# A change to a kernel

A Trainium2 kernel in raw Bass. Each change is traced through the code before it is run; then its result is given, and at the end why.

## The inputs

The reference program's inputs, by name, type and shape:

~~~text
x: float32 [4, 512, 512]
ctx_2048: float32 [4, 64, 512]
mask_BxS2_ik0: int32 [4, 64]
g_xattn: float32 [1]
g_ffn: float32 [1]
L0_xattn_Wq: float32 [512, 512]
L0_xattn_bq: float32 [512]
L0_xattn_Wk: float32 [512, 512]
L0_xattn_bk: float32 [512]
L0_xattn_Wv: float32 [512, 512]
L0_xattn_bv: float32 [512]
L0_xattn_Wo: float32 [512, 512]
L0_xattn_bo: float32 [512]
L0_xattn_ln_gamma: float32 [512]
L0_xattn_ln_beta: float32 [512]
L0_xattn_residual_scale: float32 []
L0_ffn_gate_weight: float32 [8, 512]
L0_ffn_gate_up_proj: float32 [8, 2048, 512]
L0_ffn_down_proj: float32 [8, 512, 1024]
~~~

## The kernel

This version passes the check below. Parts that the changes do not touch are left out, as marked.

~~~python
import concourse.bass as bass
from concourse import mybir
from contextlib import ExitStack
ALU = mybir.AluOpType
ACT = mybir.ActivationFunctionType
AX = mybir.AxisListType
F32 = mybir.dt.float32
F32R = mybir.dt.float32r
I32 = mybir.dt.int32
F16 = mybir.dt.float16
P = 128
H = 512
KC = H // P
NB = 4
S = 512
TT = S // P
NT = NB * TT
TOK = NB * S
T = 64
CT = (NB + 1) * T
NH, HD = 16, 32
PAIRS = NH // 2
E = 8
I = 1024
TOPK = 2
GU = 4
DH = 2
PW = 4 * 512
IC = I // P
MAXT = TOK * TOPK // P + E - 1
V_ORDER = (3, 0, 1, 2)
SLOTT = MAXT + 1
EPS = 1e-5
INV_SCALE = float(HD) ** -0.5
CLIP = 50.0 / INV_SCALE
NEG_BIG = -3.0e38
HW = H + E
def flamingo_gated_block(nc, x, ctx_t, mask, w_attn, b_cols, b_rows, gates, gate_t, w_exp, out):
    st = ExitStack()
    with st:
        def sb(name, shape, dt=F32, scope=st):
            return scope.enter_context(nc.sbuf_tensor(name, shape, dt))
        def sem(name):
            return st.enter_context(nc.semaphore(name))
        bank = [st.enter_context(nc.psum_tensor(f"bank{i}", [P, 512], F32)) for i in range(8)]
        h_dram = nc.dram_tensor("h_rows", [TOK + P, HW], F32).ap()
# ... lines 47 to 181 left out
        def f32(ap):
            return ap.bitcast(F32)
# ... lines 184 to 188 left out
        ln_bias, ln_stats, ln_mean, ln_var, ln_rstd, hs_done = (sem(n) for n in
            ("ln_bias", "ln_stats", "ln_mean", "ln_var", "ln_rstd", "hs_done"))
        xt_tr, xt_h, xt_l = sem("xt_transposed"), sem("xt_hi_done"), sem("xt_lo_done")
        c_h, c_l, kv_mm, kv_sb, k_h, k_l, v_h, v_l = (sem(n) for n in
            ("context_hi", "context_lo", "kv_product", "kv_biased", "k_hi_placed", "k_lo_placed",
# ... lines 194 to 203 left out
        hstats, hmean, hvar, hrstd, h_done = (sem(n) for n in ("h_stats", "h_mean", "h_var", "h_rstd", "h_done"))
        h_tr, h_ev, lg_mm, lg_done = (sem(n) for n in ("h_transposed", "h_evacuated", "logits_product", "logits_done"))
        x1_store, h_store, pad_store = sem("x1_stored"), sem("h_stored"), sem("pad_rows_stored")
        rt, rt_pool, rt_act, rt_pe = (sem(n) for n in ("routing_vector", "routing_pool", "routing_act", "routing_product"))
# ... lines 208 to 217 left out
        def product3(eng, psum, a_hi, a_lo, b_hi, b_lo, n=KC, first=True, last=True):
            for k in range(n):
                for j, (a, b) in enumerate(((a_hi, b_hi), (a_hi, b_lo), (a_lo, b_hi))):
                    mm = eng.matmul(psum, a(k), b(k), start=(first and k == 0 and j == 0),
                                    stop=(last and k == n - 1 and j == 2))
            return mm
        weight_halves = ((wk_hi[:, :, :], wk_lo[:, :, :]), (wv_hi[:, :, :], wv_lo[:, :, :]),
                         (w_hi[:, 0, :, :], w_lo[:, 0, :, :]), (w_hi[:, 1, :, :], w_lo[:, 1, :, :]))
        def v_heads(n, q, g):
            v = v_all[g * T:g * T + T, bass.ds(n + 1 - g, 1), :].rearrange("p o (m a d) -> p (o m) a d", m=KC, a=4)
            return v[:, :, 2 * q + g, :]
        def plain(eng):
            eng.wait_ge(wload[0], 16)
        @block.sync
        def _(sp):
# ... lines 233 to 241 left out
            def stores(n):
                for t in range(TT):
                    sp.wait_ge(x1_done, n * TT + t + 1)
                    sp.dma_start(out_rows[n * TT + t], xr[:, t, :]).then_inc(x1_store, 16)
                    sp.wait_ge(h_done, n * TT + t + 1)
                    sp.dma_start(h_rows[n * TT + t], dh[:, t, :]).then_inc(h_store, 16)
            def batch(b, back, front):
                if front:
                    sp.wait_ge(hs_done, b * TT + TT)
                    sp.dma_start(xs[:, :, :], x_b[b + 1]).then_inc(xload, 16)
                if back:
                    stores(b - 1)
                sp.wait_ge(x1_store, (b + 1) * 16 * TT)
                sp.dma_start(xr[:, :, :], x_b[b]).then_inc(rload, 16)
# ... lines 256 to 268 left out
            sp.wait_ge(h_store, 16 * (NT + TT))
            sp.wait_ge(lg_done, TT + NT)
            for p in range(GU, GU + DH):
                sp.dma_start(raw[:, p, :], w_exp[0, p]).then_inc(raw_in[p], 16)
# ... lines 273 to 283 left out
        def _(pool):
# ... lines 285 to 302 left out
            def ln_inverse(n):
                pool.wait_ge(ln_var, n + 1)
                pool.tensor_tensor(rs_a[:, :], ve_a[:, :], mhalf[:, :], ALU.pow).then_inc(ln_rstd, 1)
                pool.wait_ge(ln_rstd, n + 1)
                pool.tensor_tensor(nm_a[:, :], mn_a[:, :], rs_a[:, :], ALU.mult).then_inc(ln_bias, 1)
            def o_low(n, m):
                pool.wait_ge(o_h, n * KC + m + 1)
                pool.tensor_tensor(o_lo[:, m, :], o_n[:, m % 2, :], f32(o_hi[:, m, :]), ALU.subtract).then_inc(o_l, 1)
            def add_beta(n, t):
                pool.wait_ge(rload, (n + 1) * 16)
                pool.tensor_tensor(xr[:, t, :], xr[:, t, :], rows[:, 3, :], ALU.add).then_inc(xb_done, 1)
            def inverse_delta(n, t):
                pool.wait_ge(dvar, n * TT + t + 1)
                pool.tensor_tensor(rs[:, t:t + 1], ve[:, t:t + 1], mhalf[:, 0:1], ALU.pow).then_inc(drstd, 1)
            def inverse_h(n, t):
                pool.wait_ge(hvar, n * TT + t + 1)
                pool.tensor_tensor(rsh[:, t:t + 1], veh[:, t:t + 1], mhalf[:, 0:1], ALU.pow).then_inc(hrstd, 1)
            def batch(b, back, front):
                for s in range(PAIRS + 1):
                    if s < PAIRS:
# ... lines 323 to 325 left out
                    if s == 0 and back:
                        for m in range(KC):
                            o_low(b - 1, m)
                    if s == 2 and front:
                        ln_inverse(b + 1)
                    if 2 <= s < 6 and back:
# ... lines 332 to 338 left out
            def pattern(ap, pat, base_, cm):
                pool.iota(ap, pattern=pat, base=base_, channel_multiplier=cm,
                          allow_small_or_imprecise_dtypes=True).then_inc(rt_pool, 1)
# ... lines 342 to 372 left out
            def gather():
                pool.indirect_dma_start(out=xg[:, 0:HW], out_offset=None, in_=h_dram[:, :],
                                        in_offset=bass.IndirectOffsetOnAxis(ap=g_idx[:, 0:1], axis=0)
                                        ).then_inc(gath, 16)
# ... lines 377 to 404 left out
        def _(dve):
            dve.sem_inc(hd_l, 2)
            dve.sem_inc(lg_done, TT)
            dve.wait_ge(crload, 16)
            dve.wait_ge(c_h, 1)
            dve.tensor_tensor(c_lo[:, :, :], c_raw[:, :, :], f32(c_hi[:, :, :]), ALU.subtract).then_inc(c_l, 1)
            def split_weight(w):
                hi, lo = (a.rearrange("p k n -> p (k n)") for a in weight_halves[w])
                dve.wait_ge(w_hi_done, w + 1)
                dve.tensor_tensor(lo, raw[:, w, :], f32(hi), ALU.subtract).then_inc(w_lo_done, 1)
# ... lines 415 to 430 left out
            def x_low(n, k):
                dve.wait_ge(xt_h, n * KC + k + 1)
                dve.tensor_tensor(xt_lo[:, k, :], bank[k % 2][:, :], f32(xt_hi[:, k, :]),
                                  ALU.subtract).then_inc(xt_l, 1)
            def q_low(n, m):
                dve.wait_ge(q_h, n * KC + m + 1)
                dve.scalar_tensor_tensor(out=q_lo[:, m, :], in0=bank[2 + m % 2][:, :], scalar=bcol[:, 0, m:m + 1],
                                         in1=f32(q_hi[:, m, :]), op0=ALU.add, op1=ALU.subtract).then_inc(q_l, 1)
            def k_low(n):
                for g in range(4):
                    r = slice(g * HD, g * HD + HD)
                    c = slice((g % 2) * T, (g % 2) * T + T)
                    dve.wait_ge(k_h, n * 4 + g + 1)
                    dve.tensor_tensor(kbd_lo[r, :, c], k_all[r, :, bass.ds(n * T, T)], f32(kbd_hi[r, :, c]),
                                      ALU.subtract).then_inc(k_l, 1)
            def v_low(n):
                for i in range(4):
                    q, g = i // 2, i % 2
                    r = slice(g * T, g * T + T)
                    dve.wait_ge(v_h, n * 4 + i + 1)
                    dve.tensor_tensor(vbd_lo[r, :, q, 2 * q + g, :], v_heads(n, q, g),
                                      f32(vbd_hi[r, :, q, 2 * q + g, :]), ALU.subtract).then_inc(v_l, 1)
            def invert_sums(n):
                dve.wait_ge(den_c, n + 1)
                dve.reciprocal(rden[:, :], den[:, :]).then_inc(den_r, 1)
                dve.wait_ge(den_r, n + 1)
                dve.tensor_scalar(r_hi[:, :], rden[:, :], 1.0, None, ALU.mult).then_inc(r_h, 1)
                dve.wait_ge(r_h, n + 1)
                dve.tensor_tensor(r_lo[:, :], rden[:, :], f32(r_hi[:, :]), ALU.subtract).then_inc(r_l, 1)
            def normalise(n, m):
                dve.wait_ge(r_mm, n * KC + m + 1)
                dve.wait_ge(o_ev, n * KC + m + 1)
                if m >= 2:
                    dve.wait_ge(o_l, n * KC + m - 1)
                dve.tensor_tensor(o_n[:, m % 2, :], bank[m % 2][:, :], o_un[:, m, :], ALU.mult).then_inc(o_nd, 1)
# ... lines 466 to 492 left out
            def normalised(n, t):
                dve.wait_ge(hrstd, n * TT + t + 1)
                dve.tensor_scalar(dh[:, t, :], xr[:, t, :], mvh[:, t, 0:1], rsh[:, t:t + 1],
                                  ALU.subtract, ALU.mult).then_inc(h_done, 1)
            def keep_logits(n, t):
                dve.wait_ge(lg_mm, n * TT + t + 1)
                dve.tensor_copy(logits[:, bass.ds(n * TT + t, 1), :],
                                bank[t % 2][:, 0:E].unsqueeze(1)).then_inc(lg_done, 1)
            def batch(b, back, front):
                for s in range(PAIRS + 1):
                    if s < PAIRS:
# ... lines 504 to 508 left out
                    if s == 0:
# ... lines 510 to 517 left out
                        q_low(b, 3)
                    if s in (1, 2) and front:
                        ln_statistics(b + 1, range(2 * s - 2, 2 * s))
                    if 4 <= s < 8 and back:
                        normalised(b - 1, s - 4)
                    if 3 <= s < 7 and back:
                        residual(b - 1, s - 3)
                    if s in (4, 5) and front:
                        x_low(b + 1, 2 * s - 8)
                        x_low(b + 1, 2 * s - 7)
                    if 2 <= s < 6 and back:
                        update(b - 1, s - 2)
                    if s in (6, 7) and front:
                        q_low(b + 1, s - 6)
                    if s >= 6 and back:
                        keep_logits(b - 1, s - 6)
                if front:
                    k_low(b + 1)
                if back:
# ... lines 537 to 555 left out
            def v_bias(i, places):
                dve.wait_ge(kv_mm, i + 2)
                for place in places:
                    dve.tensor_tensor(v_all[:, place, :], bank[2 + (place - 1) % NB][:, :], rows[:, 0, :],
                                      ALU.add).then_inc(kv_sb, 1)
# ... lines 561 to 593 left out
            def split_lo(dst, hi, p, done):
                dve.tensor_tensor(dst.rearrange("p k n -> p (k n)"), raw[:, p, :],
                                  f32(hi.rearrange("p k n -> p (k n)")), ALU.subtract).then_inc(done, 1)
            def first_gu(p):
                dve.wait_ge(gu_hi, p + 1)
                split_lo(g_lo[:, p, :, :], g_hi[:, p, :, :], p, gu_split)
            step = [0]
            def link(ins):
                step[0] += 1
                ins.then_inc(rt, 1)
                dve.wait_ge(rt, step[0])
            def bc(ap):
                return ap.to_broadcast(NE3)
            dve.wait_ge(rt_pool, 12)
            dve.wait_ge(lg_done, TT + NT)
            def choose(c, lg, m):
                link(dve.tensor_reduce(m[:, :, 0], lg, AX.X, ALU.max))
                link(dve.tensor_tensor(eq[:, :, :], lg, bc(m[:, :, :]), ALU.is_equal))
                link(dve.scalar_tensor_tensor(out=tmp3[:, :, :], in0=eq[:, :, :], scalar=-float(E),
                                              in1=iota_e[:, :, :], op0=ALU.mult, op1=ALU.add))
                link(dve.tensor_reduce(i1[:, :, 0], tmp3[:, :, :], AX.X, ALU.min))
                link(dve.tensor_tensor(oh[:, c, :, :], iota_e2[:, :, :], bc(i1[:, :, :]), ALU.is_equal))
            choose(0, logits[:, :, :], m1)
            link(dve.scalar_tensor_tensor(out=lg2[:, :, :], in0=oh[:, 0, :, :], scalar=NEG_BIG,
                                          in1=logits[:, :, :], op0=ALU.mult, op1=ALU.add))
            choose(1, lg2[:, :, :], m2)
            link(dve.tensor_tensor(wk[:, 1, :], m2[:, :, 0], m1[:, :, 0], ALU.subtract))
            diff_step[0] = step[0]
            dve.memset(sel[:, NT, :], 0.0)
            link(dve.tensor_tensor(sel[:, 0:NT, :], oh[:, 0, :, :], oh[:, 1, :, :], ALU.add))
            sel_step[0] = step[0]
            dve.wait_ge(rt_act, 1)
            link(dve.tensor_scalar(wden[:, :], wk[:, 1, :], 1.0, None, ALU.add))
            link(dve.reciprocal(wk[:, 0, :], wden[:, :]))
            link(dve.tensor_scalar(wk[:, 0, :], wk[:, 0, :], tg[:, 1:2], None, ALU.mult))
            link(dve.tensor_tensor(wk[:, 1, :], wk[:, 1, :], wk[:, 0, :], ALU.mult))
            link(dve.tensor_tensor(prod[:, :, :, :], oh[:, :, :, :], wk[:, :, :].unsqueeze(3).to_broadcast(NE4), ALU.mult))
            link(dve.tensor_tensor(cw[:, :, :], prod[:, 0, :, :], prod[:, 1, :, :], ALU.add))
            dve.sem_inc(cw_ready, 1)
            dve.wait_ge(rt_pe, 1)
            link(dve.tensor_tensor(prod[:, :, :, :], oh[:, :, :, :],
                                   bank[0][:, 0:NT * E].rearrange("p (t e) -> p t e", e=E).unsqueeze(1).to_broadcast(NE4),
                                   ALU.mult))
            link(dve.tensor_reduce(rank[:, :, :], prod[:, :, :, :], AX.X, ALU.add))
            link(dve.tensor_copy(rank_i[:, :, :], rank[:, :, :]))
            link(dve.tensor_scalar(place_i[:, :, :], rank_i[:, :, :], P - 1, None, ALU.bitwise_and))
            link(dve.tensor_copy(place_f[:, :, :], place_i[:, :, :]))
            link(dve.tensor_tensor(cmp_n[:, :, :], bank[0][:, NT * E:(NT + 1) * E].unsqueeze(2).to_broadcast([P, E, 16]),
                                   iota_n[:, :, :], ALU.is_gt))
            link(dve.tensor_reduce(tl[:, :, 0], cmp_n[:, :, :], AX.X, ALU.add))
            link(dve.tensor_scalar(tl[:, :, 0], tl[:, :, 0], 1.0, None, ALU.max))
            link(dve.tensor_tensor(trm[:, :, :], tri[:, :, :],
                                   tl[:, :, 0].unsqueeze(1).to_broadcast([P, E, E]), ALU.mult))
            link(dve.tensor_reduce(tend[:, :, 0], trm[:, :, :], AX.X, ALU.add))
            link(dve.tensor_tensor(base[:, :], tend[:, :, 0], tl[:, :, 0], ALU.subtract))
            link(dve.tensor_tensor(prod[:, :, :, :], oh[:, :, :, :],
                                   base[:, :].unsqueeze(1).unsqueeze(1).to_broadcast(NE4), ALU.mult))
            link(dve.tensor_reduce(base_f[:, :, :], prod[:, :, :, :], AX.X, ALU.add))
            link(dve.tensor_scalar(tile_i[:, :, :], rank_i[:, :, :], 7, None, ALU.logical_shift_right))
            link(dve.tensor_copy(tile_f[:, :, :], tile_i[:, :, :]))
            link(dve.tensor_tensor(tile_f[:, :, :], tile_f[:, :, :], base_f[:, :, :], ALU.add))
            for c in range(TOPK):
                link(dve.tensor_tensor(oh_tile[:, c, :, :], iota_tile[:, :].unsqueeze(1).to_broadcast([P, NT, SLOTT]),
                                       tile_f[:, c, :].unsqueeze(2).to_broadcast([P, NT, SLOTT]), ALU.is_equal))
                link(dve.tensor_tensor(tok_tile[:, c, :, :], oh_tile[:, c, :, :],
                                       tok1[:, :].unsqueeze(2).to_broadcast([P, NT, SLOTT]), ALU.mult))
                link(dve.tensor_tensor(oh_place[:, c, :, :], iota_p[:, :].unsqueeze(1).to_broadcast([P, NT, P]),
                                       place_f[:, c, :].unsqueeze(2).to_broadcast([P, NT, P]), ALU.is_equal))
                token_step[c] = step[0]
            dve.wait_ge(rt_pe, 2)
            link(dve.tensor_copy(tv[:, :], bank[2][:, 0:SLOTT]))
            link(dve.tensor_scalar(tz[:, :], tv[:, :], 0.0, pidx[:, 0:1], ALU.is_equal, ALU.mult))
            link(dve.scalar_tensor_tensor(out=tz[:, :], in0=tv[:, :], scalar=-1.0, in1=tz[:, :],
                                          op0=ALU.add, op1=ALU.add))
            link(dve.tensor_copy(slot_idx[:, :], tz[:, :]))
            dve.sem_inc(slots, 1)
            link(dve.tensor_tensor(ind[:, :, :], iota_tile[:, :].unsqueeze(1).to_broadcast([P, E, SLOTT]),
                                   tend[:, :, :].to_broadcast([P, E, SLOTT]), ALU.is_ge))
            link(dve.tensor_reduce(tabf[:, :, 0], ind[:, 0:E - 1, :].rearrange("p e n -> p n e"), AX.X, ALU.add))
            link(dve.memset(tabf[:, :, 1:4], 0.0))
            link(dve.tensor_tensor(tabf[:, 0:SLOTT - 1, 1], tabf[:, 1:SLOTT, 0], tabf[:, 0:SLOTT - 1, 0], ALU.subtract))
            link(dve.tensor_copy(tabf[:, 1:SLOTT, 2], tabf[:, 0:SLOTT - 1, 1]))
            link(dve.memset(tabf[:, 0:1, 2:3], 1.0))
            link(dve.tensor_copy(tile_tab[:, :, :], tabf[:, :, :]))
            link(dve.tensor_copy(n_tiles[:, 0:1], tend[:, E - 1, :]))
            dve.sem_inc(tables, 1)
            first_gu(0)
            dve.wait_ge(gt_h, 1)
            dve.tensor_tensor(gt_lo[:, :, :].rearrange("p k n -> p (k n)"), bank[6][:, :],
                              f32(gt_hi[:, :, :].rearrange("p k n -> p (k n)")), ALU.subtract).then_inc(gt_l, 1)
            first_gu(1)
            first_gu(2)
            first_gu(3)
            used = dve.value_load(n_tiles[0:1, 0:1], min_val=1, max_val=MAXT)
            with dve.Fori(0, used) as g:
                expert = dve.value_load(tile_tab[0:1, bass.ds(g, 1), 0:1].rearrange("p a b -> p (a b)"), min_val=0, max_val=E - 1)
                last = dve.value_load(tile_tab[0:1, bass.ds(g, 1), 1:2].rearrange("p a b -> p (a b)"), min_val=0, max_val=1)
                first = dve.value_load(tile_tab[0:1, bass.ds(g, 1), 2:3].rearrange("p a b -> p (a b)"), min_val=0, max_val=1)
                def hidden_lo(p):
                    dve.wait_ge(hd_h, g * GU + p + 1)
                    dve.tensor_tensor(hd_lo[:, 2 * p:2 * p + 2, :].rearrange("p k n -> p (k n)"),
                                      bank[4 + p % 2][:, 0:256],
                                      f32(hd_hi[:, 2 * p:2 * p + 2, :].rearrange("p k n -> p (k n)")),
                                      ALU.subtract).then_inc(hd_l, 1)
                def next_lo(p):
                    dve.wait_ge(gu_hi, expert * GU + GU + p + 1)
                    split_lo(g_lo[:, p, :, :], g_hi[:, p, :, :], p, gu_split)
                def down_lo(p):
                    dve.wait_ge(dn_h, expert * DH + p + 1)
                    split_lo(dn_lo[:, p, :, :], dn_hi[:, p, :, :], GU + p, dn_split)
                with dve.If(first):
                    down_lo(0)
                for p in range(GU):
                    dve.wait_ge(silu_done, g * GU + p + 1)
                    dve.tensor_tensor(hid[:, p, :], silu[:, p, :], bank[p][:, 256:512], ALU.mult).then_inc(hid_done, 1)
                    if p >= 2:
                        hidden_lo(p - 2)
                    if p < 2:
                        with dve.If(last):
                            next_lo(p)
                    if p == 1:
                        with dve.If(first):
                            down_lo(1)
                hidden_lo(GU - 2)
                hidden_lo(GU - 1)
                dve.wait_ge(gt_h, g + 2)
                dve.tensor_tensor(gt_lo[:, :, :].rearrange("p k n -> p (k n)"), bank[6][:, :],
                                  f32(gt_hi[:, :, :].rearrange("p k n -> p (k n)")), ALU.subtract).then_inc(gt_l, 1)
                with dve.If(last):
                    next_lo(2)
                    next_lo(3)
        @block.scalar
        def _(act):
            act.sem_inc(y_free, 1)
            act.dma_start(mask_sb[:, :], mask).then_inc(cload, 16)
            act.dma_start(bcol[:, :, :], b_cols).then_inc(cload, 16)
            act.dma_start(gsc[:, :], gates.partition_broadcast(P)).then_inc(cload, 16)
            act.dma_start(gate_w[:, :, :], gate_t).then_inc(cload, 16)
            act.dma_start(rows[:, :, :], b_rows.partition_broadcast(P)).then_inc(cload, 16)
            act.wait_ge(crload, 16)
            act.activation(c_hi[:, :, :], c_raw[:, :, :], ACT.Copy).then_inc(c_h, 1)
            def split_weight(w):
                act.wait_ge(wload[w], 16)
                hi = weight_halves[w][0].rearrange("p k n -> p (k n)")
                act.activation(hi, raw[:, w, :], ACT.Copy).then_inc(w_hi_done, 1)
            def normalise_x(n, tiles=range(TT)):
                act.wait_ge(ln_bias, n + 1)
                for t in tiles:
                    act.activation(hs[:, t, :], xs[:, t, :], ACT.Identity, scale=rs_a[:, t:t + 1],
                                   bias=nm_a[:, t:t + 1]).then_inc(hs_done, 1)
            def x_high(n, chunks=range(KC)):
                for k in chunks:
                    act.wait_ge(xt_tr, n * KC + k + 1)
                    act.activation(xt_hi[:, k, :], bank[k % 2][:, :], ACT.Copy).then_inc(xt_h, 1)
            def q_high(n, m):
                act.wait_ge(q_mm, n * KC + m + 1)
                act.activation(q_hi[:, m, :], bank[2 + m % 2][:, :], ACT.Identity,
                               bias=bcol[:, 0, m:m + 1]).then_inc(q_h, 1)
            def k_high(n):
                for g in range(4):
                    r = slice(g * HD, g * HD + HD)
                    act.activation(kbd_hi[r, :, (g % 2) * T:(g % 2) * T + T], k_all[r, :, bass.ds(n * T, T)],
                                   ACT.Copy).then_inc(k_h, 1)
            def v_high(n):
                for i in range(4):
                    q, g = i // 2, i % 2
                    act.activation(vbd_hi[g * T:g * T + T, :, q, 2 * q + g, :], v_heads(n, q, g),
                                   ACT.Copy).then_inc(v_h, 1)
            def o_high(n, m):
                act.wait_ge(o_nd, n * KC + m + 1)
                act.activation(o_hi[:, m, :], o_n[:, m % 2, :], ACT.Copy).then_inc(o_h, 1)
            def h_copy(n, t):
                act.wait_ge(h_tr, n * TT + t + 1)
                act.activation(ht[:, t % 2, :, :].rearrange("p k n -> p (k n)"), bank[t % 2][:, :],
                               ACT.Copy).then_inc(h_ev, 1)
            def batch(b, back, front):
                for s in range(PAIRS + 1):
                    if s == 0:
                        q_high(b, 2)
                    if s < PAIRS:
                        act.wait_ge(s_clip, b * PAIRS + s + 1)
                        if s >= 2 or back:
                            act.wait_ge(e_l, b * PAIRS + s - 1)
                        act.activation(ex[:, s % 2, :], sc[:, s % 2, :], ACT.Exp, scale=INV_SCALE).then_inc(s_exp, 1)
                        act.wait_ge(s_exp, b * PAIRS + s + 1)
                        if s >= 2 or back:
                            act.wait_ge(pair_mm, b * PAIRS + s - 1)
                        act.activation(ex_hi[:, s % 2, :], ex[:, s % 2, :], ACT.Copy).then_inc(e_h, 1)
                    if s == 0:
                        if back:
                            o_high(b - 1, 0)
                            o_high(b - 1, 1)
                        q_high(b, 3)
                        if back:
                            o_high(b - 1, 2)
                            o_high(b - 1, 3)
                    if s == 3 and front:
                        normalise_x(b + 1)
                    if s in (4, 5) and front:
                        x_high(b + 1, range(2 * s - 8, 2 * s - 6))
                    if s in (6, 7) and front:
                        q_high(b + 1, s - 6)
                    if s == PAIRS and front:
                        act.wait_ge(s_mm, b * PAIRS + PAIRS)
                        k_high(b + 1)
                    if s >= 5 and back:
                        h_copy(b - 1, s - 5)
                    if s >= 2 and s % 2 == 0:
                        act.wait_ge(pair_mm, b * PAIRS + s)
                        if s == PAIRS:
                            act.activation(den[:, :], bank[7][0:NH, :], ACT.Copy, scale=1.0 + 1e-8).then_inc(den_c, 1)
                        act.activation(o_un[:, s // 2 - 1, :], bank[6][:, :], ACT.Copy).then_inc(o_ev, 1)
                    if s == PAIRS and front:
                        v_high(b + 1)
            split_weight(0)
            split_weight(1)
            act.wait_ge(cload, 80)
            act.activation(tg[:, 0:2], gsc[:, 0:2], ACT.Tanh).then_inc(gates_ready, 1)
            normalise_x(0)
            x_high(0, range(0, 2))
            split_weight(2)
            x_high(0, range(2, KC))
            act.wait_ge(setup, 12)
            act.wait_ge(pad_store, 48)
            act.wait_ge(kv_sb, 5)
            k_high(0)
            v_high(0)
            q_high(0, 0)
            q_high(0, 1)
            split_weight(3)
            batch(0, False, True)
            with act.Fori(1, NB - 1) as b:
                batch(b, True, True)
            batch(NB - 1, True, False)
            for m in range(KC):
                o_high(NB - 1, m)
            def split_hi(dst, p, done):
                act.activation(dst.rearrange("p k n -> p (k n)"), raw[:, p, :], ACT.Copy).then_inc(done, 1)
            def first_gu(p):
                act.wait_ge(raw_in[p], 16)
                split_hi(g_hi[:, p, :, :], p, gu_hi)
            act.wait_ge(d_mm, NT)
            first_gu(0)
            h_copy(NB - 1, 0)
            first_gu(1)
            h_copy(NB - 1, 1)
            h_copy(NB - 1, 2)
            h_copy(NB - 1, 3)
            first_gu(2)
            act.wait_ge(rt, diff_step[0])
            act.activation(wk[:, 1, :], wk[:, 1, :], ACT.Exp).then_inc(rt_act, 1)
            first_gu(3)
            act.wait_ge(tables, 1)
            act.wait_ge(gt_tr, 1)
            act.activation(gt_hi[:, :, :].rearrange("p k n -> p (k n)"), bank[6][:, :], ACT.Copy).then_inc(gt_h, 1)
            act.activation(w_cur[:, :], xg[:, H:H + 1], ACT.Copy).then_inc(w_next, 1)
            used = act.value_load(n_tiles[0:1, 0:1], min_val=1, max_val=MAXT)
            act.preload_act_table(ACT.Silu)
            with act.Fori(0, used) as g:
                expert = act.value_load(tile_tab[0:1, bass.ds(g, 1), 0:1].rearrange("p a b -> p (a b)"), min_val=0, max_val=E - 1)
                last = act.value_load(tile_tab[0:1, bass.ds(g, 1), 1:2].rearrange("p a b -> p (a b)"), min_val=0, max_val=1)
                first = act.value_load(tile_tab[0:1, bass.ds(g, 1), 2:3].rearrange("p a b -> p (a b)"), min_val=0, max_val=1)
                def hidden_hi(p):
                    act.wait_ge(hd_tr, g * GU + p + 1)
                    act.activation(hd_hi[:, 2 * p:2 * p + 2, :].rearrange("p k n -> p (k n)"),
                                   bank[4 + p % 2][:, 0:256], ACT.Copy).then_inc(hd_h, 1)
                def next_hi(p):
                    act.wait_ge(raw_in[p], expert * 16 + 32)
                    split_hi(g_hi[:, p, :, :], p, gu_hi)
                def down_hi(p):
                    act.wait_ge(raw_in[GU + p], expert * 16 + 16)
                    split_hi(dn_hi[:, p, :, :], GU + p, dn_h)
                with act.If(first):
                    down_hi(0)
                for p in range(GU):
                    act.wait_ge(gu_mm, g * GU + p + 1)
                    act.activation(silu[:, p, :], bank[p][:, 0:256], ACT.Silu).then_inc(silu_done, 1)
                    if p >= 2:
                        hidden_hi(p - 2)
                    if p < 3:
                        with act.If(last):
                            next_hi(p)
                    if p == 0:
                        with act.If(first):
                            down_hi(1)
                hidden_hi(GU - 2)
                hidden_hi(GU - 1)
                act.wait_ge(gt_tr, g + 2)
                act.activation(gt_hi[:, :, :].rearrange("p k n -> p (k n)"), bank[6][:, :], ACT.Copy).then_inc(gt_h, 1)
                with act.If(last):
                    next_hi(3)
                act.wait_ge(y_mm, g + 1)
                act.wait_ge(y_free, g + 1)
                act.wait_ge(w_next, g + 1)
                act.activation(y_sb[:, :], bank[7][:, :], ACT.Copy, scale=w_cur[:, 0:1]).then_inc(y_ready, 1)
                act.wait_ge(y_ready, g + 2)
                act.activation(w_cur[:, :], xg[:, bass.ds(expert + last + H, 1)], ACT.Copy).then_inc(w_next, 1)
        @block.tensor
        def _(pe):
            pe.sem_inc(y_ready, 1)
            pe.wait_ge(setup, 12)
            def x_transposes(n, chunks=range(KC)):
                pe.wait_ge(hs_done, n * TT + TT)
                for k in chunks:
                    if k >= 2:
                        pe.wait_ge(xt_l, n * KC + k - 1)
                    for t in range(TT):
                        tr = pe.transpose(bank[k % 2][:, t * P:(t + 1) * P], hs[:, t, k * P:(k + 1) * P], ident[:, :])
                    tr.then_inc(xt_tr, 1)
            def q_product(n, m):
                if m == 0:
                    pe.wait_ge(xt_l, n * KC + KC)
                product3(pe, bank[2 + m % 2][:, :],
                         lambda k: w_hi[:, 0, k, m * P:(m + 1) * P], lambda k: w_lo[:, 0, k, m * P:(m + 1) * P],
                         lambda k: xt_hi[:, k, :], lambda k: xt_lo[:, k, :]).then_inc(q_mm, 1)
            def scores(b, s):
                m, r = s // 2, slice((s % 2) * 64, (s % 2) * 64 + 64)
                pe.wait_ge(q_l, b * KC + m + 1)
                if s == 0:
                    pe.wait_ge(k_l, b * 4 + 4)
                if s >= 2:
                    pe.wait_ge(s_clip, b * PAIRS + s - 1)
                product3(pe, bank[4 + s % 2][:, :], lambda k: kbd_hi[r, m, :], lambda k: kbd_lo[r, m, :],
                         lambda k: q_hi[r, m, :], lambda k: q_lo[r, m, :], n=1).then_inc(s_mm, 1)
            def pv(b, s, back):
                m, j = s // 2, s % 2
                pe.wait_ge(e_l, b * PAIRS + s + 1)
                if s == 0:
                    pe.wait_ge(v_l, b * 4 + 4)
                if j == 0 and (m >= 1 or back):
                    pe.wait_ge(o_ev, b * KC + m)
                if s == 0 and back:
                    pe.wait_ge(den_c, b)
                product3(pe, bank[6][:, :],
                         lambda k: vbd_hi[:, m, j, :, :].rearrange("p a d -> p (a d)"),
                         lambda k: vbd_lo[:, m, j, :, :].rearrange("p a d -> p (a d)"),
                         lambda k: ex_hi[:, j, :], lambda k: ex_lo[:, j, :], n=1, first=(j == 0), last=(j == 1))
                at = NH - 2 - 2 * s
                for a, e_ in enumerate((ex_hi, ex_lo)):
                    mm = pe.matmul(bank[7][:, :], hsel[:, at:at + P], e_[:, j, :],
                                   start=(s == 0 and a == 0), stop=(s == PAIRS - 1 and a == 1))
                mm.then_inc(pair_mm, 1)
            def spread(n, m):
                if m == 0:
                    pe.wait_ge(r_l, n + 1)
                    pe.wait_ge(lg_done, n * TT + TT)
                if m >= 2:
                    pe.wait_ge(o_nd, n * KC + m - 1)
                for a, r_ in enumerate((r_hi, r_lo)):
                    mm = pe.matmul(bank[m % 2][:, :], bsel[:, m, :, :].rearrange("p a d -> p (a d)"), r_[:, :],
                                   start=(a == 0), stop=(a == 1))
                mm.then_inc(r_mm, 1)
            def o_product(n, t):
                if t >= 2:
                    pe.wait_ge(d_ready, n * TT + t - 1)
                for k in range(KC):
                    if t == 0:
                        pe.wait_ge(o_l, n * KC + k + 1)
                    mm = product3(pe, bank[2 + t % 2][:, :],
                                  lambda _: o_hi[:, k, t * P:(t + 1) * P], lambda _: o_lo[:, k, t * P:(t + 1) * P],
                                  lambda _: w_hi[:, 1, k, :], lambda _: w_lo[:, 1, k, :],
                                  n=1, first=(k == 0), last=(k == KC - 1))
                mm.then_inc(d_mm, 1)
            def h_transposes(n, t):
                pe.wait_ge(h_done, n * TT + t + 1)
                if t >= 2:
                    pe.wait_ge(lg_done, n * TT + TT + t - 1)
                for k in range(KC):
                    tr = pe.transpose(bank[t % 2][:, k * P:(k + 1) * P], dh[:, t, k * P:(k + 1) * P], ident[:, :])
                tr.then_inc(h_tr, 1)
            def router(n, t):
                pe.wait_ge(h_ev, n * TT + t + 1)
                for k in range(KC):
                    mm = pe.matmul(bank[t % 2][:, 0:E], ht[:, t % 2, k, :], gate_w[:, k, :],
                                   start=(k == 0), stop=(k == KC - 1))
                mm.then_inc(lg_mm, 1)
            def batch(b, back, front):
                for s in range(PAIRS + 1):
                    if s < PAIRS:
                        scores(b, s)
                    if s == 0:
                        pe.wait_ge(q_l, b * KC + 1)
                        q_product(b, 2)
                        if back:
                            spread(b - 1, 0)
                            spread(b - 1, 1)
                        pe.wait_ge(q_l, b * KC + 2)
                        q_product(b, 3)
                        if back:
                            spread(b - 1, 2)
                            spread(b - 1, 3)
                    if 2 <= s < 6 and back:
                        if s == 2:
                            pe.wait_ge(q_l, b * KC + 3)
                        if s == 3:
                            pe.wait_ge(q_l, b * KC + 4)
                        o_product(b - 1, s - 2)
                    if s in (4, 5) and front:
                        x_transposes(b + 1, range(2 * s - 8, 2 * s - 6))
                    if s in (6, 7) and front:
                        if back:
                            pe.wait_ge(d_ready, b * TT + s - 7)
                        q_product(b + 1, s - 6)
                    if s >= 6 and back:
                        router(b - 1, s - 6)
                    if s >= 1:
                        pv(b, s - 1, back)
                    if s in (5, 6) and back:
                        if front:
                            pe.wait_ge(xt_l, b * KC + KC + s - 2)
                        else:
                            pe.wait_ge(lg_done, b * TT)
                    if s >= 5 and back:
                        h_transposes(b - 1, s - 5)
                if back:
                    router(b - 1, 3)
            pe.wait_ge(c_l, 1)
            pe.wait_ge(w_lo_done, 1)
            for m in range(KC):
                mm = product3(pe, bank[6 + m // 2][:, (m % 2) * NB * T:(m % 2 + 1) * NB * T],
                              lambda k: wk_hi[:, k, m * P:(m + 1) * P], lambda k: wk_lo[:, k, m * P:(m + 1) * P],
                              lambda k: c_hi[:, k, 0:NB * T], lambda k: c_lo[:, k, 0:NB * T])
            mm.then_inc(kv_mm, 1)
            pe.wait_ge(w_lo_done, 2)
            for i, n in enumerate(V_ORDER):
                two = slice(n * T, n * T + 2 * T)
                product3(pe, bank[2 + n][:, :], lambda k: c_hi[:, k, two], lambda k: c_lo[:, k, two],
                         lambda k: wv_hi[:, k, :], lambda k: wv_lo[:, k, :]).then_inc(kv_mm, 1)
                if i < 2:
                    x_transposes(0, range(2 * i, 2 * i + 2))
            pe.wait_ge(w_lo_done, 3)
            pe.wait_ge(kv_sb, 5)
            q_product(0, 0)
            pe.wait_ge(kv_sb, 6)
            q_product(0, 1)
            pe.wait_ge(kv_sb, 2 + NB + 1)
            batch(0, False, True)
            with pe.Fori(1, NB - 1) as b:
                batch(b, True, True)
            batch(NB - 1, True, False)
            for m in range(KC):
                spread(NB - 1, m)
            for t in range(TT):
                o_product(NB - 1, t)
            for t in range(TT):
                h_transposes(NB - 1, t)
                if t >= 1:
                    router(NB - 1, t - 1)
            router(NB - 1, TT - 1)
            pe.wait_ge(rt_pool, 12)
            pe.wait_ge(rt, sel_step[0])
            selv = sel[:, :, :].rearrange("p t e -> p (t e)")
            width = (NT + 1) * E
            pe.matmul(bank[0][:, 0:width], upper[:, :], selv, start=True, stop=False, skip_group_check=True)
            for s in range(1, NT + 1):
                mm = pe.matmul(bank[0][:, s * E:width], ones[:, :], selv[:, 0:width - s * E],
                               start=False, stop=(s == NT), skip_group_check=True)
            mm.then_inc(rt_pe, 1)
            for c in range(TOPK):
                pe.wait_ge(rt, token_step[c])
                for t in range(NT):
                    mm = pe.matmul(bank[2][:, 0:SLOTT], oh_place[:, c, t, :], tok_tile[:, c, t, :],
                                   start=(c == 0 and t == 0), stop=(c == TOPK - 1 and t == NT - 1))
            mm.then_inc(rt_pe, 1)
            pe.wait_ge(tables, 1)
            def slot_rows(n):
                pe.wait_ge(gath, n * 16 + 16)
                for k in range(KC):
                    tr = pe.transpose(bank[6][:, k * P:(k + 1) * P], xg[:, k * P:(k + 1) * P], ident[:, :])
                tr.then_inc(gt_tr, 1)
            slot_rows(0)
            used = pe.value_load(n_tiles[0:1, 0:1], min_val=1, max_val=MAXT)
            with pe.Fori(0, used) as g:
                expert = pe.value_load(tile_tab[0:1, bass.ds(g, 1), 0:1].rearrange("p a b -> p (a b)"), min_val=0, max_val=E - 1)
                def hidden_t(p):
                    pe.wait_ge(hid_done, g * GU + p + 1)
                    pe.wait_ge(hd_l, g * GU + p + 1)
                    for c in range(2):
                        tr = pe.transpose(bank[4 + p % 2][:, c * P:(c + 1) * P], hid[:, p, c * P:(c + 1) * P], ident[:, :])
                    tr.then_inc(hd_tr, 1)
                def down(c):
                    if c % 2 == 0:
                        pe.wait_ge(hd_l, g * GU + c // 2 + 3)
                    if c % 4 == 0:
                        pe.wait_ge(dn_split, expert * DH + c // 4 + 1)
                    if c == 0:
                        pe.wait_ge(y_ready, g + 1)
                    mm = product3(pe, bank[7][:, :], lambda k: hd_hi[:, c, :], lambda k: hd_lo[:, c, :],
                                  lambda k: dn_hi[:, c // 4, c % 4, :], lambda k: dn_lo[:, c // 4, c % 4, :],
                                  n=1, first=(c == 0), last=(c == IC - 1))
                    if c == IC - 1:
                        mm.then_inc(y_mm, 1)
                pe.wait_ge(gt_l, g + 1)
                for p in range(GU):
                    pe.wait_ge(gu_split, expert * GU + p + 1)
                    product3(pe, bank[p][:, :], lambda k: gt_hi[:, k, :], lambda k: gt_lo[:, k, :],
                             lambda k: g_hi[:, p, k, :], lambda k: g_lo[:, p, k, :]).then_inc(gu_mm, 1)
                    if p >= 2:
                        hidden_t(p - 2)
                hidden_t(GU - 2)
                down(0)
                down(1)
                hidden_t(GU - 1)
                down(2)
                down(3)
                slot_rows(g + 1)
                for c in range(4, IC):
                    down(c)
sel_step, diff_step, token_step = [0], [0], [0, 0]
def kernel(x, ctx_2048, mask_BxS2_ik0, g_xattn, g_ffn, L0_xattn_Wq, L0_xattn_bq, L0_xattn_Wk, L0_xattn_bk,
           L0_xattn_Wv, L0_xattn_bv, L0_xattn_Wo, L0_xattn_bo, L0_xattn_ln_gamma, L0_xattn_ln_beta,
           L0_xattn_residual_scale, L0_ffn_gate_weight, L0_ffn_gate_up_proj, L0_ffn_down_proj):
    import numpy as np
    import concourse.bacc as bacc
    from concourse.bass_utils import run_bass_kernel_spmd
    def c(a):
        return np.ascontiguousarray(np.asarray(a))
    def by_rows(w):
        return np.asarray(w).T.reshape(-1, P, w.shape[0]).transpose(1, 0, 2)
    mask = np.tile(np.asarray(mask_BxS2_ik0).T, (2, 1))
    ctx_t = np.asarray(ctx_2048)[[0, 1, 2, 3, 0]].transpose(2, 0, 1).reshape(KC, P, CT).transpose(1, 0, 2)
    w_attn = np.stack([by_rows(w).reshape(P, KC * H) for w in (L0_xattn_Wk, L0_xattn_Wv, L0_xattn_Wq, L0_xattn_Wo)])
    b_cols = np.stack([np.asarray(b).reshape(KC, P).T for b in (L0_xattn_bq, L0_xattn_bk)], axis=1)
    b_rows = np.stack([np.asarray(b) for b in (L0_xattn_bv, L0_xattn_bo, L0_xattn_ln_gamma, L0_xattn_ln_beta)])
    gates = np.concatenate([np.asarray(g).reshape(1) for g in (g_xattn, g_ffn, L0_xattn_residual_scale)])
    gate_t = by_rows(L0_ffn_gate_weight)
    gu = np.asarray(L0_ffn_gate_up_proj).reshape(E, 2, GU, 256, KC, P).transpose(0, 2, 5, 4, 1, 3)
    dn = np.asarray(L0_ffn_down_proj).reshape(E, H, DH, 4, P).transpose(0, 2, 4, 3, 1)
    w_exp = np.concatenate([gu.reshape(E, GU, P, PW), dn.reshape(E, DH, P, PW)], axis=1)
    ins = dict(x=np.asarray(x).reshape(TOK, H), ctx_t=ctx_t, mask=mask, w_attn=w_attn, b_cols=b_cols,
               b_rows=b_rows, gates=gates, gate_t=gate_t, w_exp=w_exp)
    nc = bacc.Bacc("TRN2", target_bir_lowering=False, num_devices=1)
    arrays, aps = {}, {}
    for name, a in ins.items():
        arrays[f"in_{name}"] = c(a)
        aps[name] = nc.dram_tensor(f"in_{name}", a.shape, mybir.dt.from_np(a.dtype), kind="ExternalInput").ap()
    out = nc.dram_tensor("out_rows", [TOK + P, H], F32, kind="ExternalOutput").ap()
    flamingo_gated_block(nc, out=out, **aps)
    r = run_bass_kernel_spmd(nc, [arrays], core_ids=[0])
    return r.results[0]["out_rows"][:TOK].reshape(NB, S, H)
~~~

## The check

Each version is built for the chip and then run in the instruction-level simulator with its race detector on. The run must end, and the outputs must be finite and agree with the reference within bounds. A version can fail by a data race, a semaphore race, a deadlock, NaN or inf, wrong values, a read of memory that it has not written, or a refusal by the build. The simulator fills memory that was never written with NaN and refuses most reads of bytes that still belong to an earlier tile.

## Change 1, to the kernel above

~~~diff
--- before.py
+++ after.py
@@ -791,13 +791,15 @@
                         normalise_x(b + 1)
                     if s in (4, 5) and front:
                         x_high(b + 1, range(2 * s - 8, 2 * s - 6))
+                    if s == 6 and back:
+                        h_copy(b - 1, 0)
                     if s in (6, 7) and front:
                         q_high(b + 1, s - 6)
+                    if s >= 6 and back:
+                        h_copy(b - 1, s - 5)
                     if s == PAIRS and front:
                         act.wait_ge(s_mm, b * PAIRS + PAIRS)
                         k_high(b + 1)
-                    if s >= 5 and back:
-                        h_copy(b - 1, s - 5)
                     if s >= 2 and s % 2 == 0:
                         act.wait_ge(pair_mm, b * PAIRS + s)
                         if s == PAIRS:
@@ -990,6 +992,12 @@
                         o_product(b - 1, s - 2)
                     if s in (4, 5) and front:
                         x_transposes(b + 1, range(2 * s - 8, 2 * s - 6))
+                    if s == 6 and back:
+                        if front:
+                            pe.wait_ge(xt_l, b * KC + KC + 3)
+                        else:
+                            pe.wait_ge(lg_done, b * TT)
+                        h_transposes(b - 1, 0)
                     if s in (6, 7) and front:
                         if back:
                             pe.wait_ge(d_ready, b * TT + s - 7)
@@ -998,12 +1006,9 @@
                         router(b - 1, s - 6)
                     if s >= 1:
                         pv(b, s - 1, back)
-                    if s in (5, 6) and back:
-                        if front:
-                            pe.wait_ge(xt_l, b * KC + KC + s - 2)
-                        else:
-                            pe.wait_ge(lg_done, b * TT)
-                    if s >= 5 and back:
+                    if s >= 6 and back:
+                        if s == 6 and front:
+                            pe.wait_ge(xt_l, b * KC + KC + 4)
                         h_transposes(b - 1, s - 5)
                 if back:
                     router(b - 1, 3)
~~~

### Trace

1. Hunks in order.
 - ACT: `h_copy(b - 1, 0)` moves from the end of s=5 to s=6, after the exponentials and before `q_high(b+1, 0)`. It touches `bank[0]`, `ht[:, 0]`, `h_tr` and `h_ev`.
 - ACT: copies 1, 2, 3 stay at s=6, 7, 8, but now precede the `k_high` block. The old line is removed.
 - PE: `h_transposes(b - 1, 0)` moves from the end of s=5 to s=6, after `scores(b, 6)` and before `q_product(b+1, 0)`. Its wait on `xt_l` (or `lg_done`) moves with it.
 - PE: transposes 1, 2, 3 stay at the ends of s=6, 7, 8. At s=6 with front the wait `b * KC + KC + 4` stays; the second `lg_done` wait without front is gone.

2. Counts. With back, PE issues t=0 and t=1 at s=6 (s-5=1), t=2 at s=7 and t=3 at s=8. ACT issues the same four. `router` takes 0, 1, 2 at s=6, 7, 8, and 3 after the loop. In `batch(0, False, True)` nothing with back runs. Each of `h_tr` and `h_ev` still rises four per batch in t order, so the thresholds `n * TT + t + 1` match.

3. Is `bank[0]` free for the new transpose 0 when front holds? In batch b=1, `x_transposes(2, ...)` puts chunks 0 and 2 in bank 0 and chunks 1 and 3 in bank 1. Transpose 0 waits for `xt_l` 1*4+4+3 = 11. `x_low(2, 2)` raises it to 2*4+2+1 = 11, after its own wait on `xt_h`, which follows ACT's read of bank 0. Both readers of chunk 2 are done. For b=2 the number is 15 on both sides. DVE may still be reading chunk 3, but that is in bank 1.

4. Is `bank[1]` free for transpose 1? The wait is for `xt_l` 12 at b=1, and `x_low(2, 3)` gives 12. `q_product(2, 0)` already waited for n*KC+KC = 12 on the same engine. Closed.

5. Without front, b=3: `pe.wait_ge(lg_done, b * TT)` is 12. DVE starts the semaphore at 4 and adds 8 for n=0 and n=1, so bank 0 and bank 1 are clear of the logits of n=1. One wait serves both banks, because the value does not fall. The later use of these banks by `spread(2, m)` is read by `normalise`. `o_product(2, 0)` waits for `o_l` 12, which follows `o_nd` through `o_high` and `o_low`. So those reads are complete before s=6.

6. Who writes `dh[:, 0, :]` before transpose 0? `normalised(b-1, 0)` at DVE s=4 increments `h_done`, and `h_transposes` waits for n*TT+1. The transpose now reads later; could DVE overwrite the tile first? `update` is left out, but DVE must pass `keep_logits(b-1, 0)` at s=6, which waits on `lg_mm` from `router`. The router waits on `h_ev`, which comes after the transpose. A write in the next batch is behind that chain. Tiles 1 to 3 have their own `keep_logits` behind them in the same way.

7. `ht` has two slots. `h_copy(2)` writes slot 0, which `router(0)` reads. It waits for `h_tr` n*4+3, raised by transpose 2 at PE s=7, after `router(0)` at s=6. The Trainium skill's TensorE page says that matmuls start and complete in program order, so that increment also covers the router's reads. `h_copy(3)` and `router(1)` stand the same way in slot 1. In the next batch, copy 0 follows transpose 0, issued after `router(2)`; copy 1 follows `router(3)`.

8. Bank reuse inside the group: `router(0)` writes bank 0 only after `h_ev`, and `keep_logits(0)` reads it after `lg_mm`. Transpose 2 waits for `lg_done` n*4+4+1, which `keep_logits(0)` gives from the initial 4. Transpose 3 waits for n*4+6 from `keep_logits(1)`. At s=6 router 0 uses bank 0 and transpose 1 uses bank 1. Bank by bank, no collision is found.

9. Can s=6 block in a cycle? PE at b=1 runs `scores(1, 6)` (wait `s_clip` 13), transpose 0, `q_product(2, 0)`, `router(0, 0)`, `pv(5)`, transpose 1. ACT at s=6 waits for `s_clip` 15, `e_l` 13, `pair_mm` 13, then for `h_tr` 1. The scores that feed clip 6 precede transpose 0 on PE, and `pair_mm` 13 is `pv(1, 4)` from PE s=5. So ACT reaches copy 0 without needing anything that PE issues behind transpose 0.

10. Does transpose 0 need anything from ACT s=6? It needs `h_done` 1 (DVE s=4) and `xt_l` 11 (DVE s=5, fed by `x_high` at ACT s=5). Neither does. `router(0)` needs copy 0, and copy 0 precedes `q_high(2, 0)`. `q_product(2, 0)` needs `d_ready` b*TT-1 = 3. The lines of `update`/`residual` that raise it are left out, but the wait and its place behind `o_product(0, 3)` are unchanged, and neither transpose 0 nor copy 0 gates an earlier printed DVE step. DVE `q_low(2, 0)` needs `q_h`, then `keep_logits(0, 0)` needs `lg_mm`; both follow.

11. The lines of DVE and Pool `batch` that clip and form the low exponentials are partly left out. ACT's `e_h` for pair 6 is raised before copy 0, so placing copy 0 later cannot hold it back. `pv(5)` waits for `e_l` b*8+6, whose `e_h` comes from ACT s=5. Removing copy 0 from the end of s=5 does not hold that work back.

12. Does copy 3 before `k_high` close a cycle at s=8? Copy 3 waits for `h_tr` n*4+4. PE s=8 issues `router(2)` (needs copy 2, ACT s=7), `pv(7)` (`e_l` b*8+8, needing ACT s=7's `e_h`) and transpose 3. That needs `h_done` from `normalised(3)` at DVE s=7 and `lg_done` from `keep_logits(1)` at s=7. DVE reaches `k_low(b+1)` only after s=8, whose `keep_logits(2)` needs `router(2)`. None of these needs `k_h`, and `den_c` and `v_h` are not needed before transpose 3 either. No cycle.

13. Did an ACT write lean on the old wait for `h_tr` at s=5? `ex_hi[:, 0]` at s=6 is guarded by `pair_mm` b*8+5 and `ex[:, 0]` by `e_l`. `q_hi[:, 0]` is guarded by `q_mm`, behind all earlier scores on PE. `kbd_hi` is guarded by `s_mm` b*8+8 and `vbd_hi` by `pair_mm` b*8+8. `o_un[:, 2]` waits for `pair_mm` b*8+6 before reading bank 6. Its earlier reader `normalise(b-1, 2)` must precede `o_l`, which `o_product` already used.

14. Semaphores: each changed wait is a minimum on a counter with unchanged printed producers. The two `xt_l` waits name the third and fourth increments in DVE order, and no clear is added. Shapes, engines and operands are as before, and no space is added.

15. The riskiest new access is transpose 0 overwriting `bank[0]` at its new place, closed by `pe.wait_ge(xt_l, b * KC + KC + 3)` with front and by the wait of `o_product(2, 0)` for `o_l` 12 without. The reordered copy 3 is the second risk, closed by its producers lying in s=7 or ahead of `k_high`. Some DVE and Pool lines are unseen, but their printed order against the moved work gives no fault. The forecast is that it passes.

Verdict before the run: it passes the check (chance of passing: 93 in 100).

### Result

The version passed the check.

## Why change 1 passed

A near version deadlocked:

~~~text
DeadlockException: Deadlock detected!
simulate(): machine quiescent with 25 timeline(s) still parked — deadlock:
  Core 0: PE waits for ACT, ACT waits for PE.
  The program has branches, so an instruction said to be still to come may never run.
  Core 0: PE is stuck at I-2774 (Matmult, kernel.py:969): h_evacuated (Sem163) is 0 and must be >= 1. ACT I-1850 (Activation, kernel.py:767) would add 1, but ACT is stuck at it; 11 more instructions would add to it.
  Core 0: ACT is stuck at 
~~~

From that version to this one:

~~~diff
--- before.py
+++ after.py
@@ -792,4 +792,6 @@
                     if s in (4, 5) and front:
                         x_high(b + 1, range(2 * s - 8, 2 * s - 6))
+                    if s == 6 and back:
+                        h_copy(b - 1, 0)
                     if s in (6, 7) and front:
                         q_high(b + 1, s - 6)
@@ -799,6 +801,4 @@
                         act.wait_ge(s_mm, b * PAIRS + PAIRS)
                         k_high(b + 1)
-                    if s == 6 and back:
-                        h_copy(b - 1, 0)
                     if s >= 2 and s % 2 == 0:
                         act.wait_ge(pair_mm, b * PAIRS + s)
~~~

The most fragile place is the order of two copies on ACT at s=6. `router(b - 1, 0)` on PE does `pe.wait_ge(h_ev, n * TT + t + 1)`, which for the first batch with back is 1. Behind it on PE stands `h_transposes(b - 1, 1)`, which raises `h_tr` to 2. `h_copy(b - 1, 1)` waits for that 2. ACT must therefore issue copy 0 first. The passing version does, through `if s == 6 and back:` / `h_copy(b - 1, 0)` placed ahead of `if s >= 6 and back:` / `h_copy(b - 1, s - 5)`.

In the near version copy 0 stands below copy 1 and the `k_high` block. The message shows PE stuck because "h_evacuated" is 0 and must be at least 1; that is `router(0, 0)`. It names I-1850, an Activation that would itself add 1 to that semaphore, as the place where ACT is stuck. The printed text stops before its wait; likely it is copy 1 waiting for `h_tr` 2. Copy 0, already fed by transpose 0, is never reached. The rule comes from the code and the message: ACT issues in order, so the copy that releases PE must precede the copy that needs PE's next transpose. The Trainium skill's PSUM page likewise calls the ScalarE queue strict FIFO. The moved bank uses are kept by `pe.wait_ge(xt_l, b * KC + KC + 3)` and its partner with 4 where front holds, and by the wait of `o_product(2, 0)` for `o_l` 12 in the last batch.

On a chip. No chip run of this version is shown, and a pass in the simulator leaves that open.

The trace in hindsight. The forecast was right. Steps 9 and 10 decided it: copy 0 needs only `h_tr` 1, and "copy 0 precedes `q_high(2, 0)`", so `router(0, 0)` is released. The gap is copy 1 at s=6: its wait for `h_tr` 2, raised only behind `router(0, 0)` and `pv(1, 5)`, is never followed, though step 2 notes that the copies run in t order. Step 15 ranks transpose 0 and copy 3 as the risks; the near run points to copy 0 before copy 1. Steps 6, 10 and 11 touch left-out lines (`update`, `d_ready`, the clips and low exponentials); the pass settles those doubts for the simulated run only.

To carry over. When transposes and their evacuating copies are moved between two in-order queues, and two copies land in one step, check that the copy whose increment releases the other engine is issued before the copy that waits for that engine's next transpose.
